# DLRM tower in raw Bass: rescheduled timeline with two split tiles, prefetched table rounding, and layer-1 output work shared by two engines

A Trainium2 kernel in raw Bass, reviewed for correctness before it was run.

## The reference

~~~python
import numpy as np
import jax
import jax.numpy as jnp
def _softmax(x, axis=-1):
    return jax.nn.softmax(x, axis=axis)
def _gelu(x):
    return jax.nn.gelu(x, approximate=True)
def _silu(x):
    return jax.nn.silu(x)
def _sigmoid(x):
    return jax.nn.sigmoid(x)
def _layernorm(x, axis=-1, eps=1e-05):
    m = jnp.mean(x, axis=axis, keepdims=True)
    v = jnp.var(x, axis=axis, keepdims=True)
    return (x - m) / jnp.sqrt(v + eps)
def _scatter_add(tgt, idx, src, axis=0):
    return tgt.at[idx].add(src)
def _segment_sum(src, seg, n):
    return jax.ops.segment_sum(src, seg, n)
kernel_name = 'mk_dlrm_tower_d1_rec_r8_766735'
def setup_inputs(seed: int=0):
    np.random.seed(seed)
    _w = jnp.asarray
    def _rec_inputs():
        import jax
        import jax.numpy as jnp
        _tk = jax.random.key(seed)
        ids = jnp.stack([jax.random.randint(jax.random.fold_in(_tk, 200 + f), (512,), 0, v, jnp.int32) for f, v in enumerate([12500, 125000, 1250, 12500, 1000, 1000, 1000, 12500, 12500, 1250, 12500, 1250, 1000, 1250, 1250, 1250, 1000, 12500, 1250, 12500, 12500, 1250, 1250, 1000, 1250, 1250])], axis=1)
        tbl_0 = 0.05 * jax.random.normal(jax.random.fold_in(_tk, 500 + 0), (12500, 128), jnp.float32)
        tbl_1 = 0.05 * jax.random.normal(jax.random.fold_in(_tk, 500 + 1), (125000, 128), jnp.float32)
        tbl_2 = 0.05 * jax.random.normal(jax.random.fold_in(_tk, 500 + 2), (1250, 128), jnp.float32)
        tbl_3 = 0.05 * jax.random.normal(jax.random.fold_in(_tk, 500 + 3), (12500, 128), jnp.float32)
        tbl_4 = 0.05 * jax.random.normal(jax.random.fold_in(_tk, 500 + 4), (1000, 128), jnp.float32)
        tbl_5 = 0.05 * jax.random.normal(jax.random.fold_in(_tk, 500 + 5), (1000, 128), jnp.float32)
        tbl_6 = 0.05 * jax.random.normal(jax.random.fold_in(_tk, 500 + 6), (1000, 128), jnp.float32)
        tbl_7 = 0.05 * jax.random.normal(jax.random.fold_in(_tk, 500 + 7), (12500, 128), jnp.float32)
        tbl_8 = 0.05 * jax.random.normal(jax.random.fold_in(_tk, 500 + 8), (12500, 128), jnp.float32)
        tbl_9 = 0.05 * jax.random.normal(jax.random.fold_in(_tk, 500 + 9), (1250, 128), jnp.float32)
        tbl_10 = 0.05 * jax.random.normal(jax.random.fold_in(_tk, 500 + 10), (12500, 128), jnp.float32)
        tbl_11 = 0.05 * jax.random.normal(jax.random.fold_in(_tk, 500 + 11), (1250, 128), jnp.float32)
        tbl_12 = 0.05 * jax.random.normal(jax.random.fold_in(_tk, 500 + 12), (1000, 128), jnp.float32)
        tbl_13 = 0.05 * jax.random.normal(jax.random.fold_in(_tk, 500 + 13), (1250, 128), jnp.float32)
        tbl_14 = 0.05 * jax.random.normal(jax.random.fold_in(_tk, 500 + 14), (1250, 128), jnp.float32)
        tbl_15 = 0.05 * jax.random.normal(jax.random.fold_in(_tk, 500 + 15), (1250, 128), jnp.float32)
        tbl_16 = 0.05 * jax.random.normal(jax.random.fold_in(_tk, 500 + 16), (1000, 128), jnp.float32)
        tbl_17 = 0.05 * jax.random.normal(jax.random.fold_in(_tk, 500 + 17), (12500, 128), jnp.float32)
        tbl_18 = 0.05 * jax.random.normal(jax.random.fold_in(_tk, 500 + 18), (1250, 128), jnp.float32)
        tbl_19 = 0.05 * jax.random.normal(jax.random.fold_in(_tk, 500 + 19), (12500, 128), jnp.float32)
        tbl_20 = 0.05 * jax.random.normal(jax.random.fold_in(_tk, 500 + 20), (12500, 128), jnp.float32)
        tbl_21 = 0.05 * jax.random.normal(jax.random.fold_in(_tk, 500 + 21), (1250, 128), jnp.float32)
        tbl_22 = 0.05 * jax.random.normal(jax.random.fold_in(_tk, 500 + 22), (1250, 128), jnp.float32)
        tbl_23 = 0.05 * jax.random.normal(jax.random.fold_in(_tk, 500 + 23), (1000, 128), jnp.float32)
        tbl_24 = 0.05 * jax.random.normal(jax.random.fold_in(_tk, 500 + 24), (1250, 128), jnp.float32)
        tbl_25 = 0.05 * jax.random.normal(jax.random.fold_in(_tk, 500 + 25), (1250, 128), jnp.float32)
        _rk = jax.random.fold_in(_tk, 7)
        r_dense = -0.000520686 + 1.00062 * jax.random.normal(jax.random.fold_in(_rk, 101), (512, 128), jnp.float32)
        W_top1 = 0.0456912 * jax.random.normal(jax.random.fold_in(_tk, 801), (479, 512), jnp.float32)
        W_top2 = 0.0441942 * jax.random.normal(jax.random.fold_in(_tk, 802), (512, 256), jnp.float32)
        W_top3 = 0.0625 * jax.random.normal(jax.random.fold_in(_tk, 803), (256, 1), jnp.float32)
        b_top1 = jnp.zeros((512,), jnp.float32)
        b_top2 = jnp.zeros((256,), jnp.float32)
        return (r_dense, ids, tbl_0, tbl_1, tbl_2, tbl_3, tbl_4, tbl_5, tbl_6, tbl_7, tbl_8, tbl_9, tbl_10, tbl_11, tbl_12, tbl_13, tbl_14, tbl_15, tbl_16, tbl_17, tbl_18, tbl_19, tbl_20, tbl_21, tbl_22, tbl_23, tbl_24, tbl_25, W_top1, b_top1, W_top2, b_top2, W_top3)
    r_dense, ids, tbl_0, tbl_1, tbl_2, tbl_3, tbl_4, tbl_5, tbl_6, tbl_7, tbl_8, tbl_9, tbl_10, tbl_11, tbl_12, tbl_13, tbl_14, tbl_15, tbl_16, tbl_17, tbl_18, tbl_19, tbl_20, tbl_21, tbl_22, tbl_23, tbl_24, tbl_25, W_top1, b_top1, W_top2, b_top2, W_top3 = _rec_inputs()
    def _L0_rec_setup():
        import jax, jax.numpy as jnp
        import numpy as np
        B, NUM_EMBS, D = (2048, 26, 128)
        key = jax.random.key(seed)
        k1, k2 = jax.random.split(key)
        dense = jax.random.normal(k1, (B, D), dtype=jnp.float32)
        embs = jax.random.normal(k2, (B, NUM_EMBS, D), dtype=jnp.float32)
        return {'dense': dense, 'embs': embs}
    _L0_rec_all = _L0_rec_setup()
    _L0_rec_in = {k: v for k, v in _L0_rec_all.items() if k in ()}
    del _L0_rec_all
    return {'r_dense': r_dense, 'ids': ids, 'tbl_0': tbl_0, 'tbl_1': tbl_1, 'tbl_2': tbl_2, 'tbl_3': tbl_3, 'tbl_4': tbl_4, 'tbl_5': tbl_5, 'tbl_6': tbl_6, 'tbl_7': tbl_7, 'tbl_8': tbl_8, 'tbl_9': tbl_9, 'tbl_10': tbl_10, 'tbl_11': tbl_11, 'tbl_12': tbl_12, 'tbl_13': tbl_13, 'tbl_14': tbl_14, 'tbl_15': tbl_15, 'tbl_16': tbl_16, 'tbl_17': tbl_17, 'tbl_18': tbl_18, 'tbl_19': tbl_19, 'tbl_20': tbl_20, 'tbl_21': tbl_21, 'tbl_22': tbl_22, 'tbl_23': tbl_23, 'tbl_24': tbl_24, 'tbl_25': tbl_25, 'W_top1': W_top1, 'b_top1': b_top1, 'W_top2': W_top2, 'b_top2': b_top2, 'W_top3': W_top3}
def reference(r_dense, ids, tbl_0, tbl_1, tbl_2, tbl_3, tbl_4, tbl_5, tbl_6, tbl_7, tbl_8, tbl_9, tbl_10, tbl_11, tbl_12, tbl_13, tbl_14, tbl_15, tbl_16, tbl_17, tbl_18, tbl_19, tbl_20, tbl_21, tbl_22, tbl_23, tbl_24, tbl_25, W_top1, b_top1, W_top2, b_top2, W_top3):
    import jax
    import jax.numpy as jnp
    def _L0_rec_ref(dense, embs):
        import jax, jax.numpy as jnp
        import numpy as np
        B, NUM_EMBS, D = (2048, 26, 128)
        T = jnp.concatenate([dense[:, None, :], embs], axis=1)
        N = T.shape[1]
        Z = jnp.einsum('bnd,bmd->bnm', T, T)
        iu0, iu1 = jnp.triu_indices(N, k=1)
        return Z[:, iu0, iu1]
    e = jnp.stack([tbl_0[ids[:, 0]], tbl_1[ids[:, 1]], tbl_2[ids[:, 2]], tbl_3[ids[:, 3]], tbl_4[ids[:, 4]], tbl_5[ids[:, 5]], tbl_6[ids[:, 6]], tbl_7[ids[:, 7]], tbl_8[ids[:, 8]], tbl_9[ids[:, 9]], tbl_10[ids[:, 10]], tbl_11[ids[:, 11]], tbl_12[ids[:, 12]], tbl_13[ids[:, 13]], tbl_14[ids[:, 14]], tbl_15[ids[:, 15]], tbl_16[ids[:, 16]], tbl_17[ids[:, 17]], tbl_18[ids[:, 18]], tbl_19[ids[:, 19]], tbl_20[ids[:, 20]], tbl_21[ids[:, 21]], tbl_22[ids[:, 22]], tbl_23[ids[:, 23]], tbl_24[ids[:, 24]], tbl_25[ids[:, 25]]], axis=1)
    z = _L0_rec_ref(r_dense, e)
    z = z.reshape(z.shape[0], -1)
    h = jnp.concatenate([z, r_dense], axis=1)
    h = jnp.maximum(h @ W_top1 + b_top1, 0.0)
    h = jnp.maximum(h @ W_top2 + b_top2, 0.0)
    y = h @ W_top3
    return y
_drawn_inputs = setup_inputs
def setup_inputs(seed=0):
    import zlib
    import numpy as np
    out = dict(_drawn_inputs(seed))
    spreads = {'b_top1': (0.0, 0.1), 'b_top2': (0.0, 0.1)}
    factors = {}
    for name, (base, spread) in spreads.items():
        noise = np.random.default_rng([zlib.crc32(name.encode()), seed]).standard_normal(out[name].shape)
        drawn = base * np.exp(spread * noise) if base else spread * noise
        out[name] = jnp.asarray(drawn.astype(out[name].dtype))
    for name, factor in factors.items():
        out[name] = (out[name] * factor).astype(out[name].dtype)
    return out
~~~

## The kernel before

This version passed the check below.

~~~python
from contextlib import ExitStack
import concourse.bass as bass
from concourse import mybir
P = 128
BATCH = 512
TILES = BATCH // P
D = 128
SIZES = [12500, 125000, 1250, 12500, 1000, 1000, 1000, 12500, 12500, 1250, 12500, 1250, 1000, 1250, 1250, 1250, 1000,
         12500, 1250, 12500, 12500, 1250, 1250, 1000, 1250, 1250]
FIELDS = len(SIZES)
PLACES = FIELDS + 1
PAD = 32
SAMPLES = 4
Q = P // SAMPLES
H1 = 512
H2 = 256
ONEHOT = [4, 5, 6, 12, 16, 23]
OH_ROWS = 125
OH_CHUNKS = SIZES[ONEHOT[0]] // OH_ROWS
K_OH = len(ONEHOT)
ROW_TILES = 3
TABLES = 3
GATHERED = [f for f in range(FIELDS) if f not in ONEHOT]
PLACE_FIELDS = ONEHOT + GATHERED
CHUNKS = -(-FIELDS // 4)
EARLY = 4
FIRST = 1 + K_OH
BOUNDS = sorted({PLACES, 1 + 4 * EARLY, *range(FIRST, 1 + 4 * EARLY, 4), *range(1 + 4 * EARLY, PLACES, 4)})
GROUPS = [(a, b - a) for a, b in zip(BOUNDS, BOUNDS[1:])]
EARLY_GROUPS = sum(a < 1 + 4 * EARLY for a, _ in GROUPS)
HALVES = 4
QH = Q // HALVES
def stars(g, c0, c1):
    return c0, min(c1, (FIELDS - 1 - g) // 4 + 1)
def timeline():
    steps = [("dense", 0, 0)]
    for i in range(K_OH):
        steps.append(("onehot", 0, i))
    for t in range(TILES):
        last = t == TILES - 1
        before = []
        if t:
            before = [("gram", t - 1, (h, 0, CHUNKS)) for h in range(HALVES)]
            before += [("layer1", t - 1, (0, CHUNKS)), ("layer2", t - 1, 0)]
        for g in range(len(GROUPS)):
            steps.append(("rows", t, g))
            share = -(-len(before) // (EARLY_GROUPS - g)) if g < EARLY_GROUPS else 0
            steps += before[:share] if last else before[:-(-len(before) // (len(GROUPS) - g))]
            before = before[share:] if last else before[-(-len(before) // (len(GROUPS) - g)):]
            if last and g == EARLY_GROUPS - 1:
                before = []
                steps += [("gram", t, (h, 0, EARLY)) for h in range(HALVES)]
                steps.append(("layer1", t, (0, EARLY)))
    t = TILES - 1
    steps += [("gram", t, (h, EARLY, CHUNKS)) for h in range(HALVES)]
    steps += [("layer1", t, (EARLY, CHUNKS)), ("layer2", t, 0)]
    return steps
STEPS = timeline()
ACT_SAMPLES = 1
def dlrm_tower(nc, dense, ids, ids_oh, tbls, w1, w2, b2, w3, out):
    f32, f32r, i32 = mybir.dt.float32, mybir.dt.float32r, mybir.dt.int32
    ALU, ACT = mybir.AluOpType, mybir.ActivationFunctionType
    with ExitStack() as ctx:
        def sb(name, shape, dt=f32):
            return ctx.enter_context(nc.sbuf_tensor(name, shape, dt))
        def sem(name):
            return ctx.enter_context(nc.semaphore(name))
        idx = sb("idx", [P, TILES, FIELDS], i32)
        dense_sb = sb("dense_sb", [P, TILES, D])
        rows = sb("rows", [P, ROW_TILES, len(GATHERED), D])
        XT = sb("XT", [P, BATCH, PAD])
        XT_early = sb("XT_early", [P, P, PAD])
        Zt = sb("Zt", [P, CHUNKS, BATCH])
        w1_sb = sb("w1_sb", [P, CHUNKS + 1, H1])
        w2_sb = sb("w2_sb", [P, H1 // P, H2])
        b2_sb = sb("b2_sb", [P, H2])
        w3_sb = sb("w3_sb", [P, H2])
        ident = sb("ident", [P, P])
        h1 = sb("h1", [P, H1])
        h1T = sb("h1T", [P, H1 // P, P])
        h2 = sb("h2", [P, H2])
        h2w = sb("h2w", [P, H2])
        y = sb("y", [P, TILES])
        ids_bc = sb("ids_bc", [OH_ROWS, K_OH, BATCH], i32)
        rownum_i = sb("rownum_i", [OH_ROWS, OH_CHUNKS], i32)
        rownum = sb("rownum", [OH_ROWS, OH_CHUNKS])
        table = sb("table", [OH_ROWS, TABLES, OH_CHUNKS * D])
        t_hi = sb("t_hi", [OH_ROWS, 2, OH_CHUNKS * D], f32r)
        t_lo = sb("t_lo", [OH_ROWS, 2, OH_CHUNKS * D], f32r)
        hot = sb("hot", [OH_ROWS, 4, BATCH], f32r)
        tp = ctx.enter_context(nc.psum_tensor("tp", [P, 2, BATCH], f32))
        gr = ctx.enter_context(nc.psum_tensor("gr", [P, 2, QH, SAMPLES, PAD], f32))
        l1 = ctx.enter_context(nc.psum_tensor("l1", [P, H1], f32))
        l2 = ctx.enter_context(nc.psum_tensor("l2", [P, 2 * H2], f32))
        idx_in, dense_in, ids_in, w1_in, w2_in = (sem(n) for n in ("idx_in", "dense_in", "ids_in", "w1_in", "w2_in"))
        table_in = [sem(f"table_in{i}") for i in range(K_OH)]
        rows_in = [[sem(f"rows_in{t}_{g}") for g in range(len(GROUPS))] for t in range(TILES)]
        ident_zero, ident_ready, xt_ready, zt_ready = (sem(n) for n in ("ident_zero", "ident_ready", "xt_ready", "zt_ready"))
        iota_ready, rownum_ready = sem("iota_ready"), sem("rownum_ready")
        hi_ready, lo_ready, hot_ready, hot_used = (sem(n) for n in ("hi_ready", "lo_ready", "hot_ready", "hot_used"))
        early_zero, early_ready = sem("early_zero"), sem("early_ready")
        tp_full, tp_empty = sem("tp_full"), sem("tp_empty")
        gram_full, gram_dve, gram_act = sem("gram_full"), sem("gram_dve"), sem("gram_act")
        l1_full, h1_ready, l2_full, h2_sum, h2_ready, y_ready = (
            sem(n) for n in ("l1_full", "h1_ready", "l2_full", "h2_sum", "h2_ready", "y_ready"))
        y_out = sem("y_out")
        block = ctx.enter_context(nc.Block())
        @block.sync
        def _(sp):
            sp.dma_start(idx[:], ids.rearrange("(t p) f -> p t f", p=P)).then_inc(idx_in, 16)
            sp.dma_start(ids_bc[:], ids_oh.rearrange("(o k) b -> o k b", o=1).broadcast_to((OH_ROWS, K_OH, BATCH))
                         ).then_inc(ids_in, 16)
            for i, f in enumerate(ONEHOT):
                if i >= TABLES:
                    sp.wait_ge(lo_ready, i - TABLES + 1)
                sp.dma_start(table[:, i % TABLES, :], tbls[f].rearrange("(p c) d -> p (c d)", c=OH_CHUNKS)
                             ).then_inc(table_in[i], 16)
                if i == 0:
                    sp.dma_start(dense_sb[:], dense.rearrange("(t p) d -> p t d", p=P)).then_inc(dense_in, 16)
                if i == K_OH - 1:
                    sp.dma_start(w1_sb[:], w1).then_inc(w1_in, 16)
            sp.dma_start(w2_sb[:], w2.rearrange("(j p) k -> p j k", p=P)).then_inc(w2_in, 16)
            sp.dma_start(b2_sb[:], b2.rearrange("(o k) -> o k", o=1).broadcast_to((P, H2))).then_inc(w2_in, 16)
            sp.dma_start(w3_sb[:], w3.rearrange("k o -> o k").broadcast_to((P, H2))).then_inc(w2_in, 16)
            y_rows = out.rearrange("(t p) o -> p (t o)", p=P)
            for t in range(TILES):
                sp.wait_ge(y_ready, t + 1)
                with nc.allow_non_contiguous_dma(reason="one value per sample"):
                    sp.dma_start(y_rows[:, t:t + 1], y[:, t:t + 1]).then_inc(y_out, 16)
            sp.wait_ge(y_out, 16 * TILES)
        @block.gpsimd
        def _(pool):
            nc.gpsimd.memset(ident[:], 0.0).then_inc(ident_zero, 1)
            nc.gpsimd.iota(rownum_i[:], pattern=[[1, OH_CHUNKS]], base=0,
                           channel_multiplier=OH_CHUNKS).then_inc(iota_ready, 1)
            pool.wait_ge(ident_zero, 1)
            nc.gpsimd.affine_select(out=ident[:], in_=ident[:], compare_op=ALU.not_equal, fill=1.0, base=0,
                                    pattern=[[-1, P]], channel_multiplier=1).then_inc(ident_ready, 1)
            pool.wait_ge(idx_in, 16)
            for t in range(TILES):
                if t >= ROW_TILES:
                    pool.wait_ge(tp_full, 1 + len(GROUPS) * (t - ROW_TILES + 1))
                for g, (a, n) in enumerate(GROUPS):
                    for place in range(a, a + n):
                        f = PLACE_FIELDS[place - 1]
                        nc.gpsimd.indirect_dma_start(
                            rows[:, t % ROW_TILES, place - FIRST, :], None, tbls[f],
                            bass.IndirectOffsetOnAxis(ap=idx[:, t, f:f + 1], axis=0)).then_inc(rows_in[t][g], 16)
        @block.tensor
        def _(pe):
            banks, halves, hots = 0, 0, 0
            pe.wait_ge(ident_ready, 1)
            for kind, t, i in STEPS:
                if kind in ("dense", "rows", "onehot", "layer2"):
                    bank = banks % 2
                    if banks >= 2 and kind != "layer2":
                        pe.wait_ge(tp_empty, banks - 1)
                if kind == "dense":
                    pe.wait_ge(dense_in, 16)
                    for j in range(TILES):
                        last = nc.tensor.transpose(tp[:, bank, j * P:(j + 1) * P], dense_sb[:, j, :], ident[:])
                    last.then_inc(tp_full, 1)
                    banks += 1
                elif kind == "rows":
                    a, n = GROUPS[i]
                    pe.wait_ge(rows_in[t][i], 16 * n)
                    for j in range(n):
                        last = nc.tensor.transpose(tp[:, bank, j * P:(j + 1) * P], rows[:, t % ROW_TILES, a + j - FIRST, :],
                                                   ident[:])
                    last.then_inc(tp_full, 1)
                    banks += 1
                elif kind == "onehot":
                    pe.wait_ge(hi_ready, i + 1)
                    pe.wait_ge(lo_ready, i + 1)
                    for c in range(OH_CHUNKS):
                        hots += 1
                        pe.wait_ge(hot_ready, hots)
                        for part in (t_hi, t_lo):
                            last = nc.tensor.matmul(tp[:, bank, :], part[:, i % 2, c * D:(c + 1) * D],
                                                    hot[:, (hots - 1) % 4, :], start=c == 0 and part is t_hi,
                                                    stop=c == OH_CHUNKS - 1 and part is t_lo)
                        last.then_inc(hot_used, 1)
                    banks += 1
                elif kind == "gram":
                    h, c0, c1 = i
                    m0, m1 = 1 + 4 * c0, min(PLACES, 1 + 4 * c1)
                    pe.wait_ge(tp_empty, banks)
                    if c1 < CHUNKS:
                        pe.wait_ge(early_ready, EARLY_GROUPS + 1)
                    if halves == 0:
                        pe.wait_ge(xt_ready, 1)
                    if halves >= 2:
                        pe.wait_ge(gram_dve, halves - 1)
                        pe.wait_ge(gram_act, halves - 1)
                    xt = XT_early[:] if c1 < CHUNKS else XT[:, t * P:(t + 1) * P, :]
                    for q in range(QH):
                        b = SAMPLES * (h * QH + q)
                        last = nc.tensor.matmul(gr[:, halves % 2, q, :, m0 - 1:m1 - 1],
                                                xt[:, b:b + SAMPLES, :].rearrange("d s n -> d (s n)"),
                                                xt[:, b:b + SAMPLES, m0:m1], start=True, stop=True)
                    last.then_inc(gram_full, 1)
                    halves += 1
                elif kind == "layer1":
                    c0, c1 = i
                    if t == 0:
                        pe.wait_ge(w1_in, 16)
                    if c0 == 0:
                        if t:
                            pe.wait_ge(h1_ready, t)
                        nc.tensor.matmul(l1[:], XT[:, t * P:(t + 1) * P, 0],
                                         w1_sb[:, CHUNKS, :], start=True, stop=False)
                    pe.wait_ge(gram_dve, halves)
                    pe.wait_ge(gram_act, halves)
                    for c in range(c0, c1):
                        last = nc.tensor.matmul(l1[:], Zt[:, c, t * P:(t + 1) * P], w1_sb[:, c, :],
                                                start=False, stop=c == CHUNKS - 1)
                    if c1 == CHUNKS:
                        last.then_inc(l1_full, 1)
                elif kind == "layer2":
                    pe.wait_ge(h1_ready, t + 1)
                    pe.wait_ge(tp_empty, banks - 1)
                    for j in range(H1 // P):
                        last = nc.tensor.transpose(tp[:, bank, j * P:(j + 1) * P], h1[:, j * P:(j + 1) * P],
                                                   ident[:])
                    last.then_inc(tp_full, 1)
                    banks += 1
                    if t == 0:
                        pe.wait_ge(w2_in, 48)
                    if t:
                        pe.wait_ge(h2_sum, t)
                    pe.wait_ge(tp_empty, banks)
                    for j in range(H1 // P):
                        last = nc.tensor.matmul(l2[:, 0:H2], h1T[:, j, :], w2_sb[:, j, :], start=j == 0,
                                                stop=j == H1 // P - 1)
                    last.then_inc(l2_full, 1)
        def copy_gram(engine_copy, t, h, half, samples, c0, c1):
            for s in samples:
                for g in range(4):
                    a, b = stars(g, c0, c1)
                    blocks = gr[32 * s:32 * s + PLACES, half, :, s, :].rearrange("p q (c g) -> p q c g", g=4)
                    at = t * P + h * QH * SAMPLES + s
                    to = Zt[32 * g:32 * g + PLACES, a:b, at:at + (QH - 1) * SAMPLES + 1:SAMPLES]
                    last = engine_copy(to.rearrange("p c q -> p q c"),
                                       blocks[:, :, a:b, g])
            return last
        @block.scalar
        def _(act):
            banks, transposed, halves = 0, 0, 0
            act.wait_ge(zt_ready, 1)
            for kind, t, i in STEPS:
                if kind == "onehot":
                    act.wait_ge(table_in[i], 16)
                    if i >= 2:
                        act.wait_ge(hot_used, OH_CHUNKS * (i - 1))
                    nc.scalar.copy(t_hi[:, i % 2, :], table[:, i % TABLES, :]).then_inc(hi_ready, 1)
                    act.wait_ge(hot_used, OH_CHUNKS * (i + 1))
                    nc.scalar.copy(XT[:, :, 1 + i],
                                   tp[:, banks % 2, :]).then_inc(tp_empty, 1)
                    banks += 1
                elif kind == "gram":
                    h, c0, c1 = i
                    act.wait_ge(gram_full, halves + 1)
                    copy_gram(nc.scalar.copy, t, h, halves % 2, range(SAMPLES - ACT_SAMPLES, SAMPLES), c0,
                              c1).then_inc(gram_act, 1)
                    halves += 1
                elif kind in ("dense", "rows", "layer2"):
                    transposed += 1
                    act.wait_ge(tp_full, transposed)
                    if kind == "dense":
                        act.wait_ge(xt_ready, 1)
                        nc.scalar.copy(XT[:, :, 0],
                                       tp[:, banks % 2, :]).then_inc(tp_empty, 1)
                    elif kind == "rows":
                        a, n = GROUPS[i]
                        if t == TILES - 1 and i < EARLY_GROUPS:
                            nc.scalar.copy(
                                XT_early[:, :, a:a + n],
                                tp[:, banks % 2, 0:n * P].rearrange("p (n b) -> p b n", n=n)).then_inc(early_ready, 1)
                        nc.scalar.copy(
                            XT[:, t * P:(t + 1) * P, a:a + n],
                            tp[:, banks % 2, 0:n * P].rearrange("p (n b) -> p b n", n=n)).then_inc(tp_empty, 1)
                    else:
                        nc.scalar.copy(h1T[:].rearrange("p j b -> p (j b)"), tp[:, banks % 2, :]).then_inc(tp_empty, 1)
                    banks += 1
        @block.vector
        def _(dve):
            banks, halves, hots = 0, 0, 0
            nc.vector.memset(XT_early[:], 0.0).then_inc(early_zero, 1)
            dve.wait_ge(early_zero, 1)
            nc.vector.memset(XT[:, :, PLACES:PAD], 0.0).then_inc(xt_ready, 1)
            dve.wait_ge(iota_ready, 1)
            nc.vector.tensor_copy(rownum[:], rownum_i[:]).then_inc(rownum_ready, 1)
            dve.wait_ge(rownum_ready, 1)
            nc.vector.memset(Zt[:], 1.0).then_inc(zt_ready, 1)
            dve.wait_ge(zt_ready, 1)
            dve.wait_ge(ids_in, 16)
            for kind, t, i in STEPS:
                if kind == "rows" and t == TILES - 1 and i == 0:
                    dve.wait_ge(tp_empty, banks)
                    nc.vector.tensor_copy(XT_early[:, :, 0:FIRST],
                                          XT[:, t * P:(t + 1) * P, 0:FIRST]).then_inc(early_ready, 1)
                if kind in ("dense", "onehot"):
                    banks += 1
                if kind == "onehot":
                    for c in range(OH_CHUNKS):
                        if hots >= 4:
                            dve.wait_ge(hot_used, hots - 3)
                        if c == 1:
                            dve.wait_ge(hi_ready, i + 1)
                            nc.vector.tensor_tensor(t_lo[:, i % 2, :], table[:, i % TABLES, :], t_hi[:, i % 2, :].bitcast(f32),
                                                    ALU.subtract).then_inc(lo_ready, 1)
                        nc.vector.tensor_scalar(hot[:, hots % 4, :], ids_bc[:, i, :], rownum[:, c:c + 1], None,
                                                ALU.is_equal).then_inc(hot_ready, 1)
                        hots += 1
                elif kind == "gram":
                    h, c0, c1 = i
                    dve.wait_ge(gram_full, halves + 1)
                    copy_gram(nc.vector.tensor_copy, t, h, halves % 2, range(SAMPLES - ACT_SAMPLES), c0,
                              c1).then_inc(gram_dve, 1)
                    halves += 1
                elif kind == "layer1" and i[1] == CHUNKS:
                    dve.wait_ge(l1_full, t + 1)
                    if t:
                        dve.wait_ge(l2_full, t)
                    nc.vector.tensor_scalar(h1[:], l1[:], 0.0, None, ALU.max).then_inc(h1_ready, 1)
                elif kind == "layer2":
                    dve.wait_ge(l2_full, t + 1)
                    if t == 0:
                        dve.wait_ge(w2_in, 48)
                    else:
                        dve.wait_ge(y_ready, t)
                    nc.vector.tensor_tensor(h2[:], l2[:, 0:H2], b2_sb[:], ALU.add).then_inc(h2_sum, 1)
                    dve.wait_ge(h2_sum, t + 1)
                    nc.vector.scalar_tensor_tensor(out=h2w[:], in0=h2[:], scalar=0.0, in1=w3_sb[:], op0=ALU.max,
                                                   op1=ALU.mult, accum_out=y[:, t:t + 1]).then_inc(y_ready, 1)
def kernel(**inputs):
    import numpy as np
    import concourse.bacc as bacc
    from concourse import mybir as mb
    from concourse.bass_utils import run_bass_kernel_spmd as run
    nc = bacc.Bacc("TRN2", target_bir_lowering=False, num_devices=1)
    place_of = {0: 0, **{f + 1: 1 + i for i, f in enumerate(PLACE_FIELDS)}}
    top1 = np.asarray(inputs["W_top1"])
    w1 = np.zeros((P, CHUNKS + 1, H1), top1.dtype)
    row = 0
    for n in range(PLACES):
        for m in range(n + 1, PLACES):
            a, b = sorted((place_of[n], place_of[m]))
            w1[32 * ((b - 1) % 4) + a, (b - 1) // 4] = top1[row]
            row += 1
    w1[PLACES, 0] = np.asarray(inputs["b_top1"])
    w1[:, CHUNKS] = top1[row:]
    ids = np.asarray(inputs["ids"])
    arrays = {"dense": inputs["r_dense"], "ids": ids, "ids_oh": ids[:, ONEHOT].T, "w1": w1, "w2": inputs["W_top2"],
              "b2": inputs["b_top2"], "w3": inputs["W_top3"]}
    arrays.update({f"tbl_{f}": inputs[f"tbl_{f}"] for f in range(FIELDS)})
    arrays = {n: np.ascontiguousarray(a) for n, a in arrays.items()}
    aps = {n: nc.dram_tensor(n, a.shape, mb.dt.from_np(a.dtype), kind="ExternalInput").ap() for n, a in arrays.items()}
    out = nc.dram_tensor("y_out_dram", (BATCH, 1), mb.dt.float32, kind="ExternalOutput").ap()
    dlrm_tower(nc, aps["dense"], aps["ids"], aps["ids_oh"], [aps[f"tbl_{f}"] for f in range(FIELDS)], aps["w1"],
               aps["w2"], aps["b2"], aps["w3"], out)
    r = run(nc, [arrays], core_ids=[0])
    return r.results[0]["y_out_dram"]
~~~

## The change

The change shortens the critical path of the tower. Tiles 2 and 3 now start their Gram products and layer 1 early from their own `XT_early` slots, and tile 0's gathered rows interleave with the one-hot lookups. ScalarE rounds the next table one lookup ahead, and the large memsets move behind the lookups. The ReLU and the copy of the transposed `h1` are each shared between ScalarE and VectorE, and layer 2 is separated into a `turn` step and a matmul step. SBUF for the second early slot comes from two `rows` slots instead of three and three `ids_bc` slots instead of six.

~~~diff
--- before.py
+++ after.py
@@ -17,9 +17,9 @@
 ONEHOT = [4, 5, 6, 12, 16, 23]
 OH_ROWS = 125
 OH_CHUNKS = SIZES[ONEHOT[0]] // OH_ROWS
 K_OH = len(ONEHOT)
-ROW_TILES = 3
+ROW_TILES = 2
 TABLES = 3
 GATHERED = [f for f in range(FIELDS) if f not in ONEHOT]
 PLACE_FIELDS = ONEHOT + GATHERED
 CHUNKS = -(-FIELDS // 4)
@@ -35,29 +35,31 @@
 def timeline():
     steps = [("dense", 0, 0)]
     for i in range(K_OH):
         steps.append(("onehot", 0, i))
-    for t in range(TILES):
-        last = t == TILES - 1
-        before = []
-        if t:
-            before = [("gram", t - 1, (h, 0, CHUNKS)) for h in range(HALVES)]
-            before += [("layer1", t - 1, (0, CHUNKS)), ("layer2", t - 1, 0)]
-        for g in range(len(GROUPS)):
-            steps.append(("rows", t, g))
-            share = -(-len(before) // (EARLY_GROUPS - g)) if g < EARLY_GROUPS else 0
-            steps += before[:share] if last else before[:-(-len(before) // (len(GROUPS) - g))]
-            before = before[share:] if last else before[-(-len(before) // (len(GROUPS) - g)):]
-            if last and g == EARLY_GROUPS - 1:
-                before = []
-                steps += [("gram", t, (h, 0, EARLY)) for h in range(HALVES)]
-                steps.append(("layer1", t, (0, EARLY)))
+        if i >= K_OH // 2:
+            steps.append(("rows", 0, i - K_OH // 2))
+    steps += [("rows", 0, g) for g in range(K_OH - K_OH // 2, len(GROUPS))]
+    for t in range(1, TILES):
+        c0 = EARLY if t - 1 in SPLIT else 0
+        early = t in SPLIT
+        grams = [("gram", t - 1, (h, c0, CHUNKS)) for h in range(HALVES)]
+        steps += [("rows", t, 0), *grams[:2], ("rows", t, 1), *grams[2:], ("rows", t, 2)]
+        steps.append(("layer1", t - 1, (c0, CHUNKS)))
+        steps += [("gram", t, (h, 0, EARLY)) for h in range(HALVES)] if early else []
+        steps += [("rows", t, 3), ("turn", t - 1, 0)]
+        steps += [("layer1", t, (0, EARLY))] if early else []
+        steps += [("rows", t, g) for g in range(4, len(GROUPS) - 1)]
+        steps += [("layer2", t - 1, 0), ("rows", t, len(GROUPS) - 1)]
     t = TILES - 1
     steps += [("gram", t, (h, EARLY, CHUNKS)) for h in range(HALVES)]
-    steps += [("layer1", t, (EARLY, CHUNKS)), ("layer2", t, 0)]
+    steps += [("layer1", t, (EARLY, CHUNKS)), ("turn", t, 0), ("layer2", t, 0)]
     return steps
+SPLIT = [2, 3]
 STEPS = timeline()
-ACT_SAMPLES = 1
+ACT_SAMPLES = 2
+def transposes(step):
+    return sum(kind in ("dense", "rows", "turn") for kind, _, _ in STEPS[:STEPS.index(step) + 1])
 def dlrm_tower(nc, dense, ids, ids_oh, tbls, w1, w2, b2, w3, out):
     f32, f32r, i32 = mybir.dt.float32, mybir.dt.float32r, mybir.dt.int32
     ALU, ACT = mybir.AluOpType, mybir.ActivationFunctionType
     with ExitStack() as ctx:
@@ -68,9 +70,9 @@
         idx = sb("idx", [P, TILES, FIELDS], i32)
         dense_sb = sb("dense_sb", [P, TILES, D])
         rows = sb("rows", [P, ROW_TILES, len(GATHERED), D])
         XT = sb("XT", [P, BATCH, PAD])
-        XT_early = sb("XT_early", [P, P, PAD])
+        XT_early = sb("XT_early", [P, len(SPLIT), P, PAD])
         Zt = sb("Zt", [P, CHUNKS, BATCH])
         w1_sb = sb("w1_sb", [P, CHUNKS + 1, H1])
         w2_sb = sb("w2_sb", [P, H1 // P, H2])
         b2_sb = sb("b2_sb", [P, H2])
@@ -80,9 +82,9 @@
         h1T = sb("h1T", [P, H1 // P, P])
         h2 = sb("h2", [P, H2])
         h2w = sb("h2w", [P, H2])
         y = sb("y", [P, TILES])
-        ids_bc = sb("ids_bc", [OH_ROWS, K_OH, BATCH], i32)
+        ids_bc = sb("ids_bc", [OH_ROWS, TABLES, BATCH], i32)
         rownum_i = sb("rownum_i", [OH_ROWS, OH_CHUNKS], i32)
         rownum = sb("rownum", [OH_ROWS, OH_CHUNKS])
         table = sb("table", [OH_ROWS, TABLES, OH_CHUNKS * D])
         t_hi = sb("t_hi", [OH_ROWS, 2, OH_CHUNKS * D], f32r)
@@ -91,31 +93,34 @@
         tp = ctx.enter_context(nc.psum_tensor("tp", [P, 2, BATCH], f32))
         gr = ctx.enter_context(nc.psum_tensor("gr", [P, 2, QH, SAMPLES, PAD], f32))
         l1 = ctx.enter_context(nc.psum_tensor("l1", [P, H1], f32))
         l2 = ctx.enter_context(nc.psum_tensor("l2", [P, 2 * H2], f32))
-        idx_in, dense_in, ids_in, w1_in, w2_in = (sem(n) for n in ("idx_in", "dense_in", "ids_in", "w1_in", "w2_in"))
+        idx_in, dense_in, w1_in, w2_in = (sem(n) for n in ("idx_in", "dense_in", "w1_in", "w2_in"))
+        ids_in = [sem(f"ids_in{i}") for i in range(K_OH)]
         table_in = [sem(f"table_in{i}") for i in range(K_OH)]
         rows_in = [[sem(f"rows_in{t}_{g}") for g in range(len(GROUPS))] for t in range(TILES)]
         ident_zero, ident_ready, xt_ready, zt_ready = (sem(n) for n in ("ident_zero", "ident_ready", "xt_ready", "zt_ready"))
         iota_ready, rownum_ready = sem("iota_ready"), sem("rownum_ready")
         hi_ready, lo_ready, hot_ready, hot_used = (sem(n) for n in ("hi_ready", "lo_ready", "hot_ready", "hot_used"))
         early_zero, early_ready = sem("early_zero"), sem("early_ready")
         tp_full, tp_empty = sem("tp_full"), sem("tp_empty")
         gram_full, gram_dve, gram_act = sem("gram_full"), sem("gram_dve"), sem("gram_act")
-        l1_full, h1_ready, l2_full, h2_sum, h2_ready, y_ready = (
-            sem(n) for n in ("l1_full", "h1_ready", "l2_full", "h2_sum", "h2_ready", "y_ready"))
+        l1_full, h1_dve, h1_act, h1T_dve, l2_full, h2_sum, h2_ready, y_ready = (
+            sem(n) for n in ("l1_full", "h1_dve", "h1_act", "h1T_dve", "l2_full", "h2_sum", "h2_ready", "y_ready"))
         y_out = sem("y_out")
         block = ctx.enter_context(nc.Block())
         @block.sync
         def _(sp):
             sp.dma_start(idx[:], ids.rearrange("(t p) f -> p t f", p=P)).then_inc(idx_in, 16)
-            sp.dma_start(ids_bc[:], ids_oh.rearrange("(o k) b -> o k b", o=1).broadcast_to((OH_ROWS, K_OH, BATCH))
-                         ).then_inc(ids_in, 16)
             for i, f in enumerate(ONEHOT):
                 if i >= TABLES:
                     sp.wait_ge(lo_ready, i - TABLES + 1)
                 sp.dma_start(table[:, i % TABLES, :], tbls[f].rearrange("(p c) d -> p (c d)", c=OH_CHUNKS)
                              ).then_inc(table_in[i], 16)
+                if i >= TABLES:
+                    sp.wait_ge(hot_used, OH_CHUNKS * (i - TABLES + 1))
+                sp.dma_start(ids_bc[:, i % TABLES, :], ids_oh[i:i + 1, :].broadcast_to((OH_ROWS, BATCH))
+                             ).then_inc(ids_in[i], 16)
                 if i == 0:
                     sp.dma_start(dense_sb[:], dense.rearrange("(t p) d -> p t d", p=P)).then_inc(dense_in, 16)
                 if i == K_OH - 1:
                     sp.dma_start(w1_sb[:], w1).then_inc(w1_in, 16)
@@ -138,9 +143,9 @@
                                     pattern=[[-1, P]], channel_multiplier=1).then_inc(ident_ready, 1)
             pool.wait_ge(idx_in, 16)
             for t in range(TILES):
                 if t >= ROW_TILES:
-                    pool.wait_ge(tp_full, 1 + len(GROUPS) * (t - ROW_TILES + 1))
+                    pool.wait_ge(tp_full, transposes(("rows", t - ROW_TILES, len(GROUPS) - 1)))
                 for g, (a, n) in enumerate(GROUPS):
                     for place in range(a, a + n):
                         f = PLACE_FIELDS[place - 1]
                         nc.gpsimd.indirect_dma_start(
@@ -150,11 +155,11 @@
         def _(pe):
             banks, halves, hots = 0, 0, 0
             pe.wait_ge(ident_ready, 1)
             for kind, t, i in STEPS:
-                if kind in ("dense", "rows", "onehot", "layer2"):
+                if kind in ("dense", "rows", "onehot", "turn"):
                     bank = banks % 2
-                    if banks >= 2 and kind != "layer2":
+                    if banks >= 2:
                         pe.wait_ge(tp_empty, banks - 1)
                 if kind == "dense":
                     pe.wait_ge(dense_in, 16)
                     for j in range(TILES):
@@ -185,15 +190,16 @@
                     h, c0, c1 = i
                     m0, m1 = 1 + 4 * c0, min(PLACES, 1 + 4 * c1)
                     pe.wait_ge(tp_empty, banks)
                     if c1 < CHUNKS:
-                        pe.wait_ge(early_ready, EARLY_GROUPS + 1)
+                        pe.wait_ge(early_zero, 1)
+                        pe.wait_ge(early_ready, (EARLY_GROUPS + 1) * (SPLIT.index(t) + 1))
                     if halves == 0:
                         pe.wait_ge(xt_ready, 1)
                     if halves >= 2:
                         pe.wait_ge(gram_dve, halves - 1)
                         pe.wait_ge(gram_act, halves - 1)
-                    xt = XT_early[:] if c1 < CHUNKS else XT[:, t * P:(t + 1) * P, :]
+                    xt = XT_early[:, SPLIT.index(t), :, :] if c1 < CHUNKS else XT[:, t * P:(t + 1) * P, :]
                     for q in range(QH):
                         b = SAMPLES * (h * QH + q)
                         last = nc.tensor.matmul(gr[:, halves % 2, q, :, m0 - 1:m1 - 1],
                                                 xt[:, b:b + SAMPLES, :].rearrange("d s n -> d (s n)"),
@@ -205,9 +211,10 @@
                     if t == 0:
                         pe.wait_ge(w1_in, 16)
                     if c0 == 0:
                         if t:
-                            pe.wait_ge(h1_ready, t)
+                            pe.wait_ge(h1_dve, t)
+                            pe.wait_ge(h1_act, t)
                         nc.tensor.matmul(l1[:], XT[:, t * P:(t + 1) * P, 0],
                                          w1_sb[:, CHUNKS, :], start=True, stop=False)
                     pe.wait_ge(gram_dve, halves)
                     pe.wait_ge(gram_act, halves)
@@ -215,21 +222,23 @@
                         last = nc.tensor.matmul(l1[:], Zt[:, c, t * P:(t + 1) * P], w1_sb[:, c, :],
                                                 start=False, stop=c == CHUNKS - 1)
                     if c1 == CHUNKS:
                         last.then_inc(l1_full, 1)
-                elif kind == "layer2":
-                    pe.wait_ge(h1_ready, t + 1)
-                    pe.wait_ge(tp_empty, banks - 1)
+                elif kind == "turn":
+                    pe.wait_ge(h1_dve, t + 1)
+                    pe.wait_ge(h1_act, t + 1)
                     for j in range(H1 // P):
                         last = nc.tensor.transpose(tp[:, bank, j * P:(j + 1) * P], h1[:, j * P:(j + 1) * P],
                                                    ident[:])
                     last.then_inc(tp_full, 1)
                     banks += 1
+                elif kind == "layer2":
                     if t == 0:
                         pe.wait_ge(w2_in, 48)
                     if t:
                         pe.wait_ge(h2_sum, t)
                     pe.wait_ge(tp_empty, banks)
+                    pe.wait_ge(h1T_dve, t + 1)
                     for j in range(H1 // P):
                         last = nc.tensor.matmul(l2[:, 0:H2], h1T[:, j, :], w2_sb[:, j, :], start=j == 0,
                                                 stop=j == H1 // P - 1)
                     last.then_inc(l2_full, 1)
@@ -245,85 +254,101 @@
             return last
         @block.scalar
         def _(act):
             banks, transposed, halves = 0, 0, 0
-            act.wait_ge(zt_ready, 1)
+            act.wait_ge(table_in[0], 16)
+            nc.scalar.copy(t_hi[:, 0, :], table[:, 0, :]).then_inc(hi_ready, 1)
             for kind, t, i in STEPS:
                 if kind == "onehot":
-                    act.wait_ge(table_in[i], 16)
-                    if i >= 2:
-                        act.wait_ge(hot_used, OH_CHUNKS * (i - 1))
-                    nc.scalar.copy(t_hi[:, i % 2, :], table[:, i % TABLES, :]).then_inc(hi_ready, 1)
+                    if i + 1 < K_OH:
+                        act.wait_ge(table_in[i + 1], 16)
+                        if i:
+                            act.wait_ge(hot_used, OH_CHUNKS * i)
+                        nc.scalar.copy(t_hi[:, (i + 1) % 2, :], table[:, (i + 1) % TABLES, :]).then_inc(hi_ready, 1)
                     act.wait_ge(hot_used, OH_CHUNKS * (i + 1))
                     nc.scalar.copy(XT[:, :, 1 + i],
                                    tp[:, banks % 2, :]).then_inc(tp_empty, 1)
                     banks += 1
                 elif kind == "gram":
                     h, c0, c1 = i
+                    if halves == 0:
+                        act.wait_ge(zt_ready, 1)
                     act.wait_ge(gram_full, halves + 1)
                     copy_gram(nc.scalar.copy, t, h, halves % 2, range(SAMPLES - ACT_SAMPLES, SAMPLES), c0,
                               c1).then_inc(gram_act, 1)
                     halves += 1
-                elif kind in ("dense", "rows", "layer2"):
+                elif kind == "layer1" and i[1] == CHUNKS:
+                    act.wait_ge(l1_full, t + 1)
+                    if t:
+                        act.wait_ge(l2_full, t)
+                    nc.scalar.activation(h1[:, H1 // 2:], l1[:, H1 // 2:], ACT.Relu).then_inc(h1_act, 1)
+                elif kind in ("dense", "rows", "turn"):
                     transposed += 1
                     act.wait_ge(tp_full, transposed)
                     if kind == "dense":
-                        act.wait_ge(xt_ready, 1)
                         nc.scalar.copy(XT[:, :, 0],
                                        tp[:, banks % 2, :]).then_inc(tp_empty, 1)
                     elif kind == "rows":
                         a, n = GROUPS[i]
-                        if t == TILES - 1 and i < EARLY_GROUPS:
+                        if t in SPLIT and i < EARLY_GROUPS:
                             nc.scalar.copy(
-                                XT_early[:, :, a:a + n],
+                                XT_early[:, SPLIT.index(t), :, a:a + n],
                                 tp[:, banks % 2, 0:n * P].rearrange("p (n b) -> p b n", n=n)).then_inc(early_ready, 1)
                         nc.scalar.copy(
                             XT[:, t * P:(t + 1) * P, a:a + n],
                             tp[:, banks % 2, 0:n * P].rearrange("p (n b) -> p b n", n=n)).then_inc(tp_empty, 1)
                     else:
-                        nc.scalar.copy(h1T[:].rearrange("p j b -> p (j b)"), tp[:, banks % 2, :]).then_inc(tp_empty, 1)
+                        nc.scalar.copy(h1T[:, H1 // P // 2:, :].rearrange("p j b -> p (j b)"),
+                                       tp[:, banks % 2, H1 // 2:]).then_inc(tp_empty, 1)
                     banks += 1
         @block.vector
         def _(dve):
             banks, halves, hots = 0, 0, 0
-            nc.vector.memset(XT_early[:], 0.0).then_inc(early_zero, 1)
-            dve.wait_ge(early_zero, 1)
-            nc.vector.memset(XT[:, :, PLACES:PAD], 0.0).then_inc(xt_ready, 1)
             dve.wait_ge(iota_ready, 1)
             nc.vector.tensor_copy(rownum[:], rownum_i[:]).then_inc(rownum_ready, 1)
             dve.wait_ge(rownum_ready, 1)
-            nc.vector.memset(Zt[:], 1.0).then_inc(zt_ready, 1)
-            dve.wait_ge(zt_ready, 1)
-            dve.wait_ge(ids_in, 16)
             for kind, t, i in STEPS:
-                if kind == "rows" and t == TILES - 1 and i == 0:
-                    dve.wait_ge(tp_empty, banks)
-                    nc.vector.tensor_copy(XT_early[:, :, 0:FIRST],
+                if kind == "rows" and t in SPLIT and i == 0:
+                    dve.wait_ge(tp_empty, looked_up)
+                    nc.vector.tensor_copy(XT_early[:, SPLIT.index(t), :, 0:FIRST],
                                           XT[:, t * P:(t + 1) * P, 0:FIRST]).then_inc(early_ready, 1)
-                if kind in ("dense", "onehot"):
+                if kind in ("dense", "rows", "onehot", "turn"):
                     banks += 1
                 if kind == "onehot":
+                    looked_up = banks
+                    dve.wait_ge(ids_in[i], 16)
                     for c in range(OH_CHUNKS):
                         if hots >= 4:
                             dve.wait_ge(hot_used, hots - 3)
                         if c == 1:
                             dve.wait_ge(hi_ready, i + 1)
                             nc.vector.tensor_tensor(t_lo[:, i % 2, :], table[:, i % TABLES, :], t_hi[:, i % 2, :].bitcast(f32),
                                                     ALU.subtract).then_inc(lo_ready, 1)
-                        nc.vector.tensor_scalar(hot[:, hots % 4, :], ids_bc[:, i, :], rownum[:, c:c + 1], None,
+                        nc.vector.tensor_scalar(hot[:, hots % 4, :], ids_bc[:, i % TABLES, :], rownum[:, c:c + 1], None,
                                                 ALU.is_equal).then_inc(hot_ready, 1)
                         hots += 1
+                    if i == K_OH - 1:
+                        nc.vector.memset(XT[:, :, PLACES:PAD], 0.0).then_inc(xt_ready, 1)
+                        nc.vector.memset(Zt[:], 1.0).then_inc(zt_ready, 1)
+                        nc.vector.memset(XT_early[:, :, :, 1 + 4 * EARLY:PAD], 0.0).then_inc(early_zero, 1)
                 elif kind == "gram":
                     h, c0, c1 = i
+                    if halves == 0:
+                        dve.wait_ge(zt_ready, 1)
                     dve.wait_ge(gram_full, halves + 1)
                     copy_gram(nc.vector.tensor_copy, t, h, halves % 2, range(SAMPLES - ACT_SAMPLES), c0,
                               c1).then_inc(gram_dve, 1)
                     halves += 1
                 elif kind == "layer1" and i[1] == CHUNKS:
                     dve.wait_ge(l1_full, t + 1)
                     if t:
                         dve.wait_ge(l2_full, t)
-                    nc.vector.tensor_scalar(h1[:], l1[:], 0.0, None, ALU.max).then_inc(h1_ready, 1)
+                    nc.vector.tensor_scalar(h1[:, 0:H1 // 2], l1[:, 0:H1 // 2], 0.0, None,
+                                            ALU.max).then_inc(h1_dve, 1)
+                elif kind == "turn":
+                    dve.wait_ge(tp_full, transposes((kind, t, i)))
+                    nc.vector.tensor_copy(h1T[:, 0:H1 // P // 2, :].rearrange("p j b -> p (j b)"),
+                                          tp[:, (banks - 1) % 2, 0:H1 // 2]).then_inc(h1T_dve, 1)
                 elif kind == "layer2":
                     dve.wait_ge(l2_full, t + 1)
                     if t == 0:
                         dve.wait_ge(w2_in, 48)
~~~

## The check

The check is the build for the chip, then a run in the instruction-level simulator with its race detector on. The run must end, and the outputs must be finite and agree with the reference within bounds. The ways it can end:

A. it passes
B. a data race: two accesses to the same memory (SBUF, PSUM or DRAM) that nothing orders, a PSUM bank conflict among them
C. a semaphore race: a wait that different increments can meet, or an increment or clear that is not ordered with a wait and can change what the wait sees
D. deadlock or hang: instructions wait on each other for ever, whether the build finds the cycle, the simulator stops, or the run times out
E. NaN or inf turns up in an output or on the way
F. wrong values: finite, but they differ from the reference by more than the check allows
G. a read of memory that was never written or still holds another tile's data, or an access out of bounds
H. the build refuses the kernel: no space, an operand or instruction that the hardware rules do not allow, or a check of the builder such as low-precision accumulation
I. the chip stops the program with an error

## The review, before the run

**Timeline and counts.** `GROUPS` is (7,4), (11,4), (15,2), (17,4), (21,4), (25,2), and `EARLY_GROUPS` is 3. `tp` is used 35 times: 1 dense, 6 one-hot, 24 rows, 4 turns. PE, ACT and DVE all count banks over the same kinds. At `turn(0)` PE and ACT have `banks`=17, and DVE has 18 and uses `(banks - 1) % 2`, so all three name bank 1. `tp_full` leaves out one-hots, and so does `transposes()`: 12 for `turn(0)`.

**`rows` with two slots.** The pool waits for `transposes(("rows", t - ROW_TILES, len(GROUPS) - 1))`, which is 7 for t=2 and 14 for t=3 (one turn included). Both waits cover the last read of the slot. Safe.

**One-hot pipeline.**
- ACT overwrites `t_hi[(i+1)%2]` after `hot_used >= 8*i`. PE has then finished lookup i-1, and it had waited for `lo_ready`, so DVE's read is covered too.
- Table slots wait on `lo_ready`.
- `ids_bc[i%3]` is rewritten after `hot_used >= 8*(i-2)`, when every comparison of lookup i-3 has been consumed.
- Table i+1 depends only on lookups up to i-2, so ACT's prefetch closes no cycle.

**`XT_early`.** Columns 0:7 come from DVE after `tp_empty >= looked_up` (9, lookup 5 evacuated). Columns 7:17 come from ACT, and 17:32 from the memset behind `early_zero`. Each split tile adds 4 to `early_ready`, and PE waits for 4, then 8. Neither writer reaches tile 3 before consuming tile 2's early Gram, so no other increment can meet the first wait.

**`Zt`, `XT` padding.** Both Gram writers wait for `zt_ready`, and PE waits for `xt_ready`. The padding memset and ACT's column writes touch disjoint elements. The old version already had interleaved writes of this kind.

**`l1`, `h1`, `h1T`, `l2`.** A new `l1` group waits for both `h1_dve` and `h1_act`. The early groups of tiles 2 and 3 stay open in `l1`'s own bank. `h1` and `h1T` are rewritten only after `l2_full >= t`. Layer 2 waits for `tp_empty` and `h1T_dve`, so DVE's half of the turn bank is read before `rows(t,5)` reuses it.

**Space and shapes.** `rows` saves 10240 bytes per partition and `ids_bc` 6144. `XT_early` adds 16384, so the total stays about 207856. PSUM still uses eight banks: tp 2, gr 4, l1 1, l2 1. Each `ids_oh[i:i+1, :]` broadcast matches its [125, 512] destination. ReLU without a bias keeps the arithmetic.

**Least trusted: two engines in one PSUM bank.** `l1` is exactly one bank. After the same `l1_full`, DVE runs `nc.vector.tensor_scalar(h1[:, 0:H1 // 2], l1[:, 0:H1 // 2], ...)`. ACT runs `nc.scalar.activation(h1[:, H1 // 2:], l1[:, H1 // 2:], ACT.Relu)`. Both cover all 128 partitions, and no semaphore stands between them.

The turn repeats the pattern. After the same `tp_full`, ACT reads `tp[:, banks % 2, H1 // 2:]` and DVE reads `tp[:, (banks - 1) % 2, 0:H1 // 2]` in the same bank.

Disjoint columns do not separate them. The Trainium skill's PSUM page says ScalarE and VectorE reads overlapping in one bank and 32-partition quadrant collide, whichever columns they touch. `copy_gram` is different: it shares a bank, but `32 * s` puts ACT in quadrants 2 and 3 and DVE in 0 and 1. The old version read `l1` with DVE only and `tp` with ACT only, so its pass says nothing about this pattern.

No element has an unordered write, so a detector that needs a write in every pair would accept it. A detector that applies the bank rule stops at the first layer-1 evacuation of tile 0. No line of the kernel closes this suspicion.

Chances: A 0.42, B 0.49, C 0.01, D 0.02, E 0.01, F 0.02, G 0.01, H 0.01, I 0.01

Forecast: B

## The result

The version failed with a data race.

~~~text
PsumBankConflict: PSUM bank conflict (core 0): Activation READ(l1) and the earlier DVE READ(l1) both use PSUM bank 6, partitions 0-31, and nothing orders them: the earlier instruction is DVE instruction #91 and engine Activation is only synchronized with DVE instructions through #90. Two engines may not access one 2048-byte PSUM bank within the same 32-partition quadrant at the same time, reads included and whether or not their bytes overlap (here partitions 0-127 on DVE and 0-127 on Activation): the bank is one single-ported RAM per partition and the hardware does not arbitrate. On trn2 the NEFF runs to completion and NRT reports TRAINIUM_NC_ERROR_TYPE_PSUM_COLLISION (NRT_EXEC_COMPLETED_WITH_ERR, code 1004), a colliding read can return corrupted data and a colliding Activation or DVE write is mostly dropped; measured for every pairing of a PE write, an Activation read or write and a DVE read or write in one block, clean across quadrants and across banks. Order the two with a semaphore wait, or put them on different banks. (neuron-cc's scheduler fences such pairs, in a pass concourse does not run; Tile serializes the accesses to each PSUM bank.)
Prior Instruction I-1495 : DVE TensorScalarPtr wait:S[l1_full]>=1 out=[dt.float32@h1_set:[[512, 128], [1, 256]]] in=[dt.float32@l1_set:[[512, 128], [1, 256]], 0] op0=AluOpType.max reverse0=False op1=AluOpType.bypass reverse1=False apply_transpose=False is_tensor_scalar_addr=False is_scalar_tensor_tensor=False is_tensor_tensor_scan=False negate_second_output=False  update:S[h1_dve]++1
Current Instruction I-1105 : ACT Activation wait:S[l1_full]>=1 out=[dt.float32@h1_set+256:[[512, 128], [1, 256]]] in=[dt.float32@l1_set+256:[[512, 128], [1, 256]], 0, 1, 0] func=ActivationFunctionType.Relu  update:S[h1_act]++1
~~~

## The repair

A later version passed the same check. Against the failing version:

~~~diff
--- before.py
+++ after.py
@@ -104,8 +104,8 @@
         early_zero, early_ready = sem("early_zero"), sem("early_ready")
         tp_full, tp_empty = sem("tp_full"), sem("tp_empty")
         gram_full, gram_dve, gram_act = sem("gram_full"), sem("gram_dve"), sem("gram_act")
-        l1_full, h1_dve, h1_act, h1T_dve, l2_full, h2_sum, h2_ready, y_ready = (
-            sem(n) for n in ("l1_full", "h1_dve", "h1_act", "h1T_dve", "l2_full", "h2_sum", "h2_ready", "y_ready"))
+        l1_full, h1_ready, l2_full, h2_sum, h2_ready, y_ready = (
+            sem(n) for n in ("l1_full", "h1_ready", "l2_full", "h2_sum", "h2_ready", "y_ready"))
         y_out = sem("y_out")
         block = ctx.enter_context(nc.Block())
         @block.sync
@@ -212,8 +212,7 @@
                         pe.wait_ge(w1_in, 16)
                     if c0 == 0:
                         if t:
-                            pe.wait_ge(h1_dve, t)
-                            pe.wait_ge(h1_act, t)
+                            pe.wait_ge(h1_ready, t)
                         nc.tensor.matmul(l1[:], XT[:, t * P:(t + 1) * P, 0],
                                          w1_sb[:, CHUNKS, :], start=True, stop=False)
                     pe.wait_ge(gram_dve, halves)
@@ -224,8 +223,7 @@
                     if c1 == CHUNKS:
                         last.then_inc(l1_full, 1)
                 elif kind == "turn":
-                    pe.wait_ge(h1_dve, t + 1)
-                    pe.wait_ge(h1_act, t + 1)
+                    pe.wait_ge(h1_ready, t + 1)
                     for j in range(H1 // P):
                         last = nc.tensor.transpose(tp[:, bank, j * P:(j + 1) * P], h1[:, j * P:(j + 1) * P],
                                                    ident[:])
@@ -237,7 +235,6 @@
                     if t:
                         pe.wait_ge(h2_sum, t)
                     pe.wait_ge(tp_empty, banks)
-                    pe.wait_ge(h1T_dve, t + 1)
                     for j in range(H1 // P):
                         last = nc.tensor.matmul(l2[:, 0:H2], h1T[:, j, :], w2_sb[:, j, :], start=j == 0,
                                                 stop=j == H1 // P - 1)
@@ -276,11 +273,6 @@
                     copy_gram(nc.scalar.copy, t, h, halves % 2, range(SAMPLES - ACT_SAMPLES, SAMPLES), c0,
                               c1).then_inc(gram_act, 1)
                     halves += 1
-                elif kind == "layer1" and i[1] == CHUNKS:
-                    act.wait_ge(l1_full, t + 1)
-                    if t:
-                        act.wait_ge(l2_full, t)
-                    nc.scalar.activation(h1[:, H1 // 2:], l1[:, H1 // 2:], ACT.Relu).then_inc(h1_act, 1)
                 elif kind in ("dense", "rows", "turn"):
                     transposed += 1
                     act.wait_ge(tp_full, transposed)
@@ -297,8 +289,7 @@
                             XT[:, t * P:(t + 1) * P, a:a + n],
                             tp[:, banks % 2, 0:n * P].rearrange("p (n b) -> p b n", n=n)).then_inc(tp_empty, 1)
                     else:
-                        nc.scalar.copy(h1T[:, H1 // P // 2:, :].rearrange("p j b -> p (j b)"),
-                                       tp[:, banks % 2, H1 // 2:]).then_inc(tp_empty, 1)
+                        nc.scalar.copy(h1T[:].rearrange("p j b -> p (j b)"), tp[:, banks % 2, :]).then_inc(tp_empty, 1)
                     banks += 1
         @block.vector
         def _(dve):
@@ -342,12 +333,7 @@
                     dve.wait_ge(l1_full, t + 1)
                     if t:
                         dve.wait_ge(l2_full, t)
-                    nc.vector.tensor_scalar(h1[:, 0:H1 // 2], l1[:, 0:H1 // 2], 0.0, None,
-                                            ALU.max).then_inc(h1_dve, 1)
-                elif kind == "turn":
-                    dve.wait_ge(tp_full, transposes((kind, t, i)))
-                    nc.vector.tensor_copy(h1T[:, 0:H1 // P // 2, :].rearrange("p j b -> p (j b)"),
-                                          tp[:, (banks - 1) % 2, 0:H1 // 2]).then_inc(h1T_dve, 1)
+                    nc.vector.tensor_scalar(h1[:], l1[:], 0.0, None, ALU.max).then_inc(h1_ready, 1)
                 elif kind == "layer2":
                     dve.wait_ge(l2_full, t + 1)
                     if t == 0:
~~~

## Which parts matter

Each of these was run through the same check:

- only the part of the repair at lines 240 to 240 (from `pe.wait_ge(h1T_dve, t + 1)`) of the failing version: failed with a data race, as before
- only the part of the repair at lines 279 to 283 (from `elif kind == "layer1" and i[1] == CHUNKS:`) of the failing version: deadlocked ("DeadlockException: Deadlock detected! / simulate(): machine quiescent with 26 timeline(s) still parked — deadlock: /   core 0 I-1107: parked on SemWait { wait: SyncWait { sync_type: semaphore, id: 152, ant_name: Some("tp_full"), wait_mode: sem_ge_imm, wait_value: Some(12), wait_reg: None }, receive_overhead_ns: 8 }")

## Why

**The fault.** The change split two PSUM evacuations between ScalarE and VectorE. `l1` is `[P, H1]` in fp32, which is 2048 bytes per partition, so it fills one bank. `tp` takes banks 0 and 1 and `gr` takes 2 to 5, so `l1` is the bank 6 of the message.

At the `layer1` step DVE runs `nc.vector.tensor_scalar(h1[:, 0:H1 // 2], l1[:, 0:H1 // 2], 0.0, None,`. ACT runs `nc.scalar.activation(h1[:, H1 // 2:], l1[:, H1 // 2:], ACT.Relu).then_inc(h1_act, 1)`. Both span all 128 partitions, hence every quadrant. Their waits are on `l1_full` and, after tile 0, on `l2_full`, both raised by PE. These order them after PE but not after each other. Disjoint columns do not help, because the rule goes by bank and quadrant.

**How the message arises.** Both printed instructions wait for `l1_full` >= 1, so this is tile 0. Leaving waits out, DVE's instructions up to there are:
- 1 copy of `rownum`
- 6 × 9 = 54 in the lookups
- 3 memsets
- 4 × 2 × 4 = 32 Gram copies

That makes 90, and the ReLU half is #91. PE's `pe.wait_ge(gram_dve, halves)` precedes the matmuls that raise `l1_full`. ACT is therefore ordered behind the last Gram copy, #90, and not behind #91.

**The second pair.** The `turn` step has the same shape. ACT reads `tp[:, banks % 2, H1 // 2:]` and DVE reads `tp[:, (banks - 1) % 2, 0:H1 // 2]`, one bank, both after the same `tp_full` count. The failing run stopped before reaching it.

**The repair.** Two deletions cure the fault. Without ACT's `layer1` branch, and with DVE's ReLU widened to `h1[:]` and `l1[:]`, only DVE reads `l1`. Without DVE's `turn` branch, and with ACT's copy widened to `tp[:, banks % 2, :]`, only ACT reads the turn bank. This removes the concurrent accesses rather than hiding them, at the price of the parallel evacuation. The merge of `h1_dve` and `h1_act` into `h1_ready`, and the loss of `h1T_dve`, follow from the deletions.

**The runs of parts.** Dropping only `pe.wait_ge(h1T_dve, t + 1)` failed with the same race. That wait comes later on PE and orders neither `l1` read.

Dropping only ACT's `layer1` branch ended in a deadlock. On PE, `turn` for tile 0 still has `pe.wait_ge(h1_act, t + 1)` ahead of its transposes, and nothing increments `h1_act` any more. Those transposes would raise `tp_full` from 11 (1 dense, 6 rows of tile 0, 4 of tile 1) to 12. ACT and DVE wait for 12 at their own `turn` steps, which matches the printed `wait_value: Some(12)`. PE waits for an increment that no longer exists, and the other two wait for PE. The race was not reported before that stop, which agrees with the ACT read being one of its two sides.

**Unrelated.** `ROW_TILES = 2`, `SPLIT`, the larger `XT_early`, the `ids_bc` slots, the prefetched rounding and `ACT_SAMPLES = 2` all remain in the passing version.

**Not settled.** No run shows the checker reporting the `turn` pair. A semaphore between the two halves, or halves in separate banks, is not run. The engine of I-1107 is not printed.

## On a chip

Yes, it can do harm where the two reads overlap in time, and here both are released by the same `l1_full` increment. The PSUM page of the Trainium skill reports that ScalarE and VectorE reads in one bank and quadrant raise `PSUM_COLLISION` even at disjoint columns, that the run ends with status 1004, and that the readers mostly get wrong data. The check did not run this kernel on a chip.

## The review in hindsight

The review named the fault, the two lines, the letter and the place where the tool stopped: "the first layer-1 evacuation of tile 0". The deciding step was to set aside disjoint columns and ask which bank and quadrants each engine touches, and what stands between the two reads after `l1_full`.

It also explained correctly why `copy_gram` is different. ACT takes samples 2 and 3, so partitions from 64 up, and DVE stays below 64. The passing version keeps that sharing.

The weak step is "a detector that needs a write in every pair would accept it", which put 0.42 on a pass. The rule that the review had just stated counts reads against reads, so only a guess about the detector spoke for a pass. No line of the code did.

## What to carry to other kernels

When a change divides the evacuation of a PSUM tile between ScalarE and VectorE, compare bank and 32-partition quadrant, not columns. Two reads conflict as well, and a shared wait on the producer does not order the two readers. Splitting by quadrant, as `copy_gram` does here, passed the same check. When one of two readers is taken out, look for the waits on its semaphore too: one left behind stops the program on a count that nothing raises, and before one is removed, check that another wait covers what it ordered.
